# A change to a kernel

A Trainium2 kernel in raw Bass. Each change is traced through the code before it is run; then its result is given, and at the end why.

## The inputs

From the reference program:

~~~python
kernel_name = 'mk_lm_tower_d1_tok_ids1024_r4_37292a'
~~~

The reference program's inputs, by name, type and shape:

~~~text
x: int32 [4, 512]
L0_tok_coeff_weight: float32 [50257, 4]
L0_tok_base_embed_weight: float32 [4, 256]
L0_tok_lang_bias: float32 [4, 256]
L0_attn_w_qkv: float32 [256, 768]
L0_attn_w_proj: float32 [256, 256]
L0_ffn_rW1: float32 [256, 512]
L0_ffn_rb1: float32 [512]
L0_ffn_rW2: float32 [512, 4]
L0_ffn_rb2: float32 [4]
L0_ffn_We1: float32 [4, 256, 1024]
L0_ffn_be1: float32 [4, 1024]
L0_ffn_We2: float32 [4, 1024, 256]
L0_ffn_be2: float32 [4, 256]
~~~

## The kernel

This version passes the check below. Parts that the changes do not touch are left out, as marked.

~~~python
import numpy as np
import concourse.bass as bass
from concourse import mybir
F32, F32R, BF16, I32 = mybir.dt.float32, mybir.dt.float32r, mybir.dt.bfloat16, mybir.dt.int32
ALU, ACT, AX = mybir.AluOpType, mybir.ActivationFunctionType, mybir.AxisListType
P = 128
BATCH, SEQ, D = 4, 512, 256
NB = 4
HEADS, DH = 16, 16
E, HID, RHID = 4, 1024, 512
TB = SEQ // P
NT = BATCH * TB
KD = D // P
UNITS = 2 * BATCH
UH = 8
ROWS = P // UH
ZF = 4 * HEADS + NB
ZR = ZF + ZF // 2
EB, RB = HID // P, RHID // P
PT = 1280
EPS = 1e-5
SCALE_D, LANG = 16.0, 2
NEG = -1e30
KB_AT = {0: (0, 512), 1: (512, 896), 2: (1024, 1280), 3: (896, 1024)}
def attention_order():
    prep = lambda b: [[("soft", b)], [("mix", b), ("CT", b)], [("H", b, 0)], [("H", b, 1), ("rstd", b)],
                      [("keys", b), ("KT", b)], [("variants", b), ("QA", b, 0)], [("QA", b, 1)]]
    post = lambda b: [[("ZT", b)], [("ZF", b)], [("H2", b, 0)], [("H2", b, 1), ("rstd2", b)],
                      [("zab", b)], [("ZA", b, 0)], [("ZA", b, 1)]]
    order = [("BcT",), ("QKV",), ("Arep",)]
    for slot in prep(0):
        order += slot
    for u in range(UNITS + 1):
        side = [[] for _ in range(8)]
        if u == 0:
            side = [[("M",)], [("McT",)], [("fold", 0, 0)], [("fold", 1, 0)], [("fold", 1, 1)],
                    [], [("fold", 2, 0)], [("fold", 2, 1)]]
        if u % 2 and (u + 1) // 2 < BATCH:
            side = [[]] + prep((u + 1) // 2)
        if u % 2 == 0 and u >= 4:
            side = [[]] + post((u - 4) // 2)
        if u == 2:
            side[3] = [("w2", 0)]
        if u >= 1:
            order.append(("max", u - 1))
            side[0] = [("shift", u - 1)] + side[0]
        for qd in range(2):
            s = [("S", u, 10 * qd + k) for k in range(10)] if u < UNITS else [None] * 10
            t = [("T", u - 1, 6 * qd + x) for x in range(6)] if u >= 1 else [None] * 6
            q = 2 * (u - 1) + qd - 1
            v = [("PV", q, kb) for kb in range(4)] if q >= 0 else [None] * 4
            x = side[4 * qd:4 * qd + 4]
            row = [s[0], s[1], s[2], *x[0], v[0], t[0], s[3], v[1], t[1], s[4], *x[1], s[5], t[2], v[2], s[6], t[3],
                   *x[2], s[7], v[3], ("Zs", q // 4) if q >= 0 and q % 4 == 3 else None, t[4], s[8], *x[3], t[5], s[9]]
            order += [r for r in row if r]
    order += [("PV", 2 * UNITS - 1, kb) for kb in range(4)] + [("Zs", BATCH - 1)]
    for slot in post(BATCH - 1):
        order += slot
    return order
def ffn_order():
    order = []
    for c in range(BATCH):
        order += [("up", RB * c + b) for b in range(RB)]
        if c:
            order += [("logits", c - 1), ("LT", c - 1)]
    extra = {0: [("logits", BATCH - 1), ("LT", BATCH - 1)], 1: [("route",)], 6: [("w2", 1)]}
    for c in range(BATCH):
        for k, what in enumerate(("FZ", "FH", "FH")):
            extra.setdefault(8 * c + 4 + k, []).append((what, c) if what == "FZ" else (what, c, k - 1))
    for e in (2, 3):
        extra.setdefault(32 * (e - 1) + 4, []).append(("fold", e + 1, 0))
        extra.setdefault(32 * (e - 1) + 6, []).append(("fold", e + 1, 1))
        extra.setdefault(32 * (e - 1) + 14, []).append(("w2", e))
    n = E * BATCH * EB
    for j in range(n + 2):
        if j < n:
            order += [("up", RB * BATCH + j), ("split", j)]
        if j >= 2:
            order.append(("down", j - 2))
            if (j - 2) % EB == EB - 1:
                order.append(("combine", (j - 2) // EB))
        order += extra.get(j, [])
    return order
MISC = ("BcT", "QKV", "Arep", "CT", "H", "KT", "QA", "M", "McT", "fold", "shift", "ZT", "ZF", "H2", "ZA",
        "LT", "FZ", "FH")
def tower_kernel(nc, x, coeff_w, base_w, lang_w, w_qkv, w_proj, rW1, rb1, rW2, rb2, We1, be1, We2, be2, out):
    order = attention_order() + ffn_order()
    misc_at = {item: n for n, item in enumerate(i for i in order if i[0] in MISC)}
    at = [(nc.sbuf_base + 31) // 32 * 32]
    def place(name, shape, dt=F32, over=None):
        size = int(np.prod(shape[1:])) * (2 if dt == BF16 else 4)
        size = (size + 31) // 32 * 32
        here = at if over is None else over
        t = nc.alloc_sbuf_tensor_at(name, shape, dt, offset=here[0])
        here[0] += size
        return t
# ... lines 97 to 112 left out
    BcT = place("BcT", [P, KD, NB])
# ... lines 114 to 116 left out
    Arep = place("Arep", [P, 2, P])
    VBexp = place("VBexp", [P, 2, 2 * UH * NB])
    M2 = place("M2", [P, D])
    M2c = place("M2c", [P, D])
    McT = place("McT", [P, KD, ZF])
# ... lines 122 to 125 left out
    CP = place("CP", [P, TB, P])
# ... lines 127 to 130 left out
    rstd = place("rstd", [P, 2, TB])
    U = place("U", [P, TB, NB])
    KE = place("KE", [P, TB, ROWS])
# ... lines 134 to 139 left out
    nm = place("nm", [P, TB, UH])
    mexp = place("mexp", [P, TB, UH, ROWS])
    Zs = place("Zs", [P, SEQ])
    rec = place("rec", [P, TB, HEADS])
    Z = place("Z", [P, NT, P])
    ZTs = place("ZTs", [P, SEQ])
    bn = place("bn", [P, TB, 6])
    mv = place("mv", [P, TB, 2])
    rstd2 = place("rstd2", [P, 2, TB])
    Zr = place("Zr", [P, TB, ZF])
    zab = place("zab", [P, TB, 2, P])
    ZAB = place("ZAB", [P, 2, NT * P], F32R)
    raw1 = place("raw1", [P, KD, HID])
    rawr = place("rawr", [P, KD, RHID])
    flo = place("flo", [ZF, HID], F32R)
    W1 = [place(f"W1_{i}", [P, 2, EB, P], F32R) for i in range(2)]
    WR = place("WR", [P, 2, RB, P], F32R)
# ... lines 157 to 163 left out
    L = place("L", [P, NT, E])
# ... lines 165 to 170 left out
    UK = [place(f"UK{i}", [P, UH, SEQ], F32R) for i in range(2)]
    PQ = [place(f"PQ{i}", [P, 4, PT]) for i in range(2)]
# ... lines 173 to 179 left out
    LG = place("LG", [P, SEQ], over=over_p)
# ... lines 181 to 183 left out
    psS = nc.alloc_psum_tensor("psS", [P, 2, 512], F32)
    psT = nc.alloc_psum_tensor("psT", [P, 4, 512], F32)
    psV = nc.alloc_psum_tensor("psV", [P, 512], F32)
    psM = nc.alloc_psum_tensor("psM", [P, 512], F32)
    psM4 = psM[:, :].rearrange("p (t c) -> p t c", c=P)
    psM2 = psM[:, :].rearrange("p (t c) -> p t c", c=D)
    sem = lambda name: nc.alloc_semaphore(name)
# ... lines 191 to 199 left out
    misc_written, misc_read = sem("misc_written"), sem("misc_read")
    logit_shift, base_exp, coeff_ready = sem("logit_shift"), sem("base_exp"), sem("coeff_ready")
    rstd_ready, ke_ready, vst_ready = sem("rstd_ready"), sem("ke_ready"), sem("vst_ready")
    keys_ready, qh_ready = sem("keys_ready"), sem("qh_ready")
    s_ready, max_done, mexp_ready = sem("s_ready"), sem("max_done"), sem("mexp_ready")
    t_ready, exp_done, mask_done, pv_done = sem("t_ready"), sem("exp_done"), sem("mask_done"), sem("pv_done")
    zs_done, var2_ready, rstd2_ready, zab_ready = sem("zs_done"), sem("var2_ready"), sem("rstd2_ready"), sem("zab_ready")
    hi_ready, lo_ready = sem("hi_ready"), sem("lo_ready")
    w1_filled = [sem(f"w1_filled{f}") for f in range(E + 1)]
    w2_hi, w2_lo = sem("w2_hi"), sem("w2_lo")
    up_ready, gelu_done, logits_ready, lg_done = sem("up_ready"), sem("gelu_done"), sem("logits_ready"), sem("lg_done")
    rl_ready, rexp_done, w_ready = sem("rl_ready"), sem("rexp_done"), sem("w_ready")
    split_done, down_done, comb_done = sem("split_done"), sem("down_done"), sem("comb_done")
    stored = sem("stored")
    N_UP_R = RB * BATCH
    fold_before = {("fold", f, ch): n for n, (_, f, ch) in enumerate(i for i in misc_at if i[0] == "fold")}
    with nc.Block() as block:
        @block.sync
        def _(sp):
            with nc.allow_non_contiguous_dma("token ids by tile; small vectors"):
                sp.dma_start(idx[:, :], x.rearrange("b (t p) -> p (b t)", p=P)).then_inc(idx_in, 16)
# ... lines 221 to 229 left out
                sp.wait_ge(zeroed, 2)
                sp.dma_start(M2[ZF:ZF + E, :], be2).then_inc(be2_in, 16)
                sp.dma_start(rW2p[:, :, 0:E], rW2.rearrange("(p b) n -> p b n", b=RB)).then_inc(small_in, 16)
                sp.dma_start(b1r[:, :], rb1.rearrange("(p b) -> p b", b=RB)).then_inc(small_in, 16)
                sp.dma_start(b1e[:, :, :], be1.rearrange("e (p b) -> p e b", b=EB)).then_inc(small_in, 16)
# ... lines 235 to 261 left out
        def _(pool):
            links = [0]
            def link(ins):
                links[0] += 1
                ins.then_inc(pool_link, 1)
                pool.wait_ge(pool_link, links[0])
            pool.wait_ge(idx_in, 16)
            for b in range(BATCH):
# ... lines 270 to 287 left out
                g.affine_select(out=lo_rows8[:, :], in_=lo_rows8[:, :], compare_op=ALU.is_ge, fill=0.0,
                                base=3 * NB - 1, pattern=[[ROWS, UH]], channel_multiplier=-1).then_inc(consts, 1)
                link(g.memset(minus_half[:, :], -0.5))
                link(g.memset(ident_b[:, :], 0.0))
# ... lines 292 to 294 left out
                g.affine_select(out=neg_mask[:, :], in_=neg_mask[:, :], compare_op=ALU.is_ge, fill=NEG, base=0,
                                pattern=[[0, 2], [-1, P]], channel_multiplier=1).then_inc(consts, 1)
                link(g.memset(tri[:, :, :, :], 1.0))
                g.affine_select(out=tri[:, :, :, :], in_=tri[:, :, :, :], compare_op=ALU.is_ge, fill=0.0, base=-1,
                                pattern=[[0, NT], [1, E], [-1, E]], channel_multiplier=0).then_inc(consts, 1)
            def inverse_root(pair, src, scale):
                link(nc.gpsimd.tensor_scalar(pair[:, 0, :], src, scale, EPS, ALU.mult, ALU.add))
                return nc.gpsimd.tensor_tensor(pair[:, 1, :], pair[:, 0, :], minus_half[:, :], ALU.pow)
            for item in order:
                kind = item[0]
                if kind == "rstd":
                    b = item[1]
                    pool.wait_ge(misc_read, misc_at[("H", b, 1)] + 1)
                    if b:
                        pool.wait_ge(ke_ready, b)
                    inverse_root(rstd, sq[:, :], 1.0 / D).then_inc(rstd_ready, 1)
                elif kind == "rstd2":
                    b = item[1]
                    pool.wait_ge(var2_ready, b + 1)
                    inverse_root(rstd2, mv[:, :, 1], 1.0).then_inc(rstd2_ready, 1)
                elif kind == "variants":
                    b = item[1]
                    pool.wait_ge(misc_read, misc_at[("KT", b)] + 1)
                    if b >= 2:
                        pool.wait_ge(t_ready, 12 * 2 * (b - 1))
                    for h in range(UH):
                        nc.gpsimd.tensor_scalar(UK[b % 2][:, h, :], KTs[:, :], head_mask[:, h:h + 1], 1.0,
                                                ALU.mult, ALU.mult).then_inc(keys_ready, 1)
                elif kind == "T" and item[2] % 6 == 5:
                    q = 2 * item[1] + item[2] // 6
                    pool.wait_ge(exp_done, 6 * q + 6)
                    for kb in range(TB):
                        d = PQ[q % 2][:, :, KB_AT[kb][0]:KB_AT[kb][0] + P]
                        nc.gpsimd.affine_select(out=d, in_=d, compare_op=ALU.is_ge, fill=0.0, base=0,
                                                pattern=[[0, 4], [1, P]], channel_multiplier=-1
                                                ).then_inc(mask_done, 1)
                elif kind == "w2":
                    e = item[1]
                    pool.wait_ge(w2_hi, e + 1)
                    nc.gpsimd.tensor_tensor(W2[e % 2][:, 1, :, :], raw2[e % 2][:, :, :], W2[e % 2][:, 0, :, :].bitcast(F32),
                                            ALU.subtract).then_inc(w2_lo, 1)
        @block.tensor
        def _(pe):
            mm = nc.tensor.matmul
            def misc_begin(item):
                if misc_at[item]:
                    pe.wait_ge(misc_read, misc_at[item])
            def turn(src, rows, cols, n=TB):
                for t in range(n):
                    last = nc.tensor.transpose(psM[0:cols, P * t:P * t + rows], src(t), ident[0:rows, 0:rows])
                return last
            pe.wait_ge(consts, 1)
            for item in order:
# ... lines 348 to 378 left out
                elif kind == "fold":
# ... lines 380 to 386 left out
                    for k in range(KD):
                        last = mm(psM[0:ZF, :], McT[:, k, :], src[:, k, 512 * ch:512 * (ch + 1)],
                                  start=(k == 0), stop=(k == KD - 1))
                    last.then_inc(misc_written, 1)
                elif kind == "CT":
                    pe.wait_ge(coeff_ready, item[1] + 1)
                    turn(lambda t: CP[:, t, :], P, P).then_inc(misc_written, 1)
                elif kind == "H":
                    for t in range(2):
                        c0 = P * (2 * item[2] + t)
                        last = mm(psM2[:, t, :], CTs[:, c0:c0 + P], Bcr[:, :], start=True, stop=True)
                    last.then_inc(misc_written, 1)
                elif kind == "KT":
                    pe.wait_ge(ke_ready, item[1] + 1)
                    turn(lambda t: KE8[:, t, :, :].rearrange("p h r -> p (h r)"), P, P).then_inc(misc_written, 1)
                elif kind == "QA":
                    mm(psM[:, :], Arep[:, item[2], :], KTs[:, :], start=True, stop=True).then_inc(misc_written, 1)
                elif kind == "shift":
                    pe.wait_ge(mexp_ready, item[1] + 1)
                    turn(lambda t: mexp[:, t, :, :].rearrange("p h r -> p (h r)"), P, P).then_inc(misc_written, 1)
                elif kind == "ZT":
                    pe.wait_ge(zs_done, item[1] + 1)
                    turn(lambda t: Zs[:, P * t:P * (t + 1)], P, P).then_inc(misc_written, 1)
                elif kind == "ZF":
                    turn(lambda t: Z[:, TB * item[1] + t, :], P, P).then_inc(misc_written, 1)
                elif kind in ("H2", "FH"):
                    pe.wait_ge(be2_in, 16)
                    for t in range(2):
                        c0 = P * (2 * item[2] + t)
                        last = mm(psM2[:, t, :], ZTs[:, c0:c0 + P], M2[:, :], start=True, stop=True)
                    last.then_inc(misc_written, 1)
                elif kind == "ZA":
                    if item[2] == 0:
                        pe.wait_ge(zab_ready, item[1] + 1)
                    turn(lambda t: zab[:, t, item[2], 0:ZR], P, ZR).then_inc(misc_written, 1)
                elif kind == "S":
                    _, u, k = item
                    b, g = u // 2, u % 2
                    n = 20 * u + k
                    if k == 0:
                        pe.wait_ge(misc_read, misc_at[("QA", b, g)] + 1)
                        pe.wait_ge(keys_ready, UH * (b + 1))
                        if u == 0:
                            pe.wait_ge(consts, 4)
                    if n >= 2:
                        pe.wait_ge(max_done, n - 1)
                    ps = psS[:, n % 2, :]
                    h = 4 * (k // 10) + 0
                    h = 4 * (k // 10) + 2 * ((k % 10) // 5)
                    kk = k % 5
                    def score(cols, head, qb, width, start):
                        mm(cols, RQ1[g][:, P * qb:P * (qb + 1)], UK[b % 2][:, head, 0:width], start=start, stop=False,
                           skip_group_check=True)
                    if kk in (0, 2):
                        score(ps, h + kk // 2, 3, 512, True)
                        last = mm(ps[:, 384:512], ident_b[:, :], neg_mask[:, 0:P], start=False, stop=True,
                                  skip_group_check=True)
# ... lines 444 to 456 left out
                elif kind == "T":
# ... lines 458 to 460 left out
                    if k == 0:
                        pe.wait_ge(misc_read, misc_at[("shift", u)] + 1)
                    if n >= 2:
                        pe.wait_ge(exp_done, n - 1)
                    ps = psT[:, 2 * (n % 2):2 * (n % 2) + 2, :]
                    h = 4 * (k // 6) + 2 * ((k % 6) // 3)
                    def score(cols, head, kb, q0):
                        return mm(cols, UK[b % 2][:, head, P * kb:P * (kb + 1)], RQ2[g][:, q0:SEQ], start=True,
                                  stop=True, skip_group_check=True)
# ... lines 470 to 475 left out
                        score(ps[:, 0, 0:256], h, 2, 256)
                        last = score(ps[:, 0, 256:512], h + 1, 2, 256)
                    last.then_inc(t_ready, 1)
                elif kind == "PV":
                    _, q, kb = item
                    b, r = q // 4, q % 4
                    pe.wait_ge(mask_done, 4 * q + kb + 1)
                    if kb == 0:
                        pe.wait_ge(vst_ready, b + 1)
                        if r == 0 and b:
                            pe.wait_ge(zs_done, b)
                    c0, c1 = KB_AT[kb]
                    for j in range(4):
                        last = mm(psV[32 * j:32 * j + 32, P * kb:SEQ], Vst[b % 2][:, kb, 32 * r:32 * r + 32],
                                  PQ[q % 2][:, j, c0:c1], start=(r == 0 and kb == 0), stop=(r == 3 and kb == 3),
                                  skip_group_check=True)
                    if kb == TB - 1:
                        last.then_inc(pv_done, 1)
                elif kind == "up":
                    i = item[1]
                    if i == 0:
                        pe.wait_ge(max_done, 20 * UNITS)
                    if i < N_UP_R:
                        c, b, w = i // RB, i % RB, WR
                        if b == 0:
                            pe.wait_ge(misc_read, misc_at[("ZA", c, 1)] + 1)
                        if i == 0:
                            pe.wait_ge(w1_filled[0], 48)
# ... lines 504 to 515 left out
                elif kind == "logits":
                    c = item[1]
                    pe.wait_ge(gelu_done, RB * (c + 1))
                    if c == 0:
                        pe.wait_ge(small_in, 64)
# ... lines 521 to 553 left out
        def _(act):
            A = nc.scalar.activation
            def out_of_misc(item, dst, src):
                act.wait_ge(misc_written, misc_at[item] + 1)
                A(dst, src, ACT.Copy).then_inc(misc_read, 1)
            for item in order:
# ... lines 560 to 580 left out
                elif kind == "fold":
                    _, f, ch = item
                    n = fold_before[item]
                    act.wait_ge(misc_written, misc_at[item] + 1)
                    if f >= 3 and ch == 0:
                        act.wait_ge(up_ready, N_UP_R + BATCH * EB * (f - 2))
                    nb = RB if f == 0 else EB
                    dst = WR if f == 0 else W1[(f - 1) % 2]
                    np_ = 512 // nb
                    A(dst[0:ZF, 0, :, np_ * ch:np_ * (ch + 1)],
                      psM[0:ZF, :].rearrange("z (p b) -> z b p", b=nb), ACT.Copy).then_inc(hi_ready, 1)
                elif kind == "T":
                    _, u, k = item
                    n, q = 12 * u + k, 2 * u + k // 6
                    act.wait_ge(t_ready, n + 1)
                    if k % 6 == 0 and q >= 2:
                        act.wait_ge(pv_done, q - 1)
                    j = 2 * ((k % 6) // 3)
                    ps = psT[:, 2 * (n % 2):2 * (n % 2) + 2, :]
                    if k % 3 < 2:
                        A(PQ[q % 2][:, j + k % 3, 0:1024], ps.rearrange("p n c -> p (n c)"), ACT.Exp
                          ).then_inc(exp_done, 1)
                    else:
                        A(PQ[q % 2][:, j:j + 2, 1024:PT], ps[:, 0, :].rearrange("p (n c) -> p n c", c=256), ACT.Exp
                          ).then_inc(exp_done, 1)
                elif kind in ("ZF", "FZ"):
                    out_of_misc(item, ZTs[:, :], psM[:, :])
                elif kind == "ZA":
                    out_of_misc(item, ZAB[0:ZR, item[2], SEQ * item[1]:SEQ * (item[1] + 1)], psM[0:ZR, :])
                elif kind == "FH":
                    t0 = TB * item[1] + 2 * item[2]
                    if item[1] == 0 and item[2] == 0:
                        act.wait_ge(t_ready, 12 * UNITS)
                    out_of_misc(item, acc[:, t0:t0 + 2, :], psM2[:, :, :])
                elif kind == "up":
                    i = item[1]
                    act.wait_ge(up_ready, i + 1)
                    if i == 0:
                        act.wait_ge(pv_done, 2 * UNITS)
                        act.wait_ge(small_in, 64)
                    if i < N_UP_R:
                        c, b = i // RB, i % RB
                        if c >= 2 and b == 0:
                            act.wait_ge(logits_ready, c - 1)
                        A(rh[c % 2][:, b, :], psS[:, i % 2, :], ACT.Gelu, bias=b1r[:, b:b + 1]).then_inc(gelu_done, 1)
                    else:
                        j = i - N_UP_R
                        e, b = j // (BATCH * EB), j % EB
                        if j >= 2:
                            act.wait_ge(split_done, j - 1)
                        A(hbuf[j % 2][:, :], psS[:, i % 2, :], ACT.Gelu, bias=b1e[:, e, b:b + 1]).then_inc(gelu_done, 1)
                elif kind == "route":
# ... lines 633 to 635 left out
        def _(dve):
            v = nc.vector
            links = [0]
            def link(ins):
                links[0] += 1
                ins.then_inc(dve_link, 1)
                dve.wait_ge(dve_link, links[0])
            def bc(ap, shape):
                return ap.broadcast_to(shape)
            v.memset(M2[:, :], 0.0).then_inc(zeroed, 1)
            v.memset(rW2p[:, :, :], 0.0).then_inc(zeroed, 1)
            v.memset(Bcr[:, :], 0.0).then_inc(zeroed, 1)
# ... lines 648 to 651 left out
            for p0 in (0, 4 * HEADS):
# ... lines 653 to 656 left out
                link(v.scalar_tensor_tensor(dst, rows_b[r, 0, :], SCALE_D, rows_b[r, 1, :], ALU.mult, ALU.add))
            def centre(dst, src, rows):
                link(v.tensor_reduce(stat[0:rows, 0:1], src, AX.X, ALU.add))
                link(v.tensor_scalar(stat[0:rows, 1:2], stat[0:rows, 0:1], 1.0 / D, None, ALU.mult))
                return v.tensor_scalar(dst, src, stat[0:rows, 1:2], None, ALU.subtract)
            centre(Bcr[0:NB, :], Bcr[0:NB, :], NB).then_inc(bases_ready, 1)
            dve.wait_ge(bases_ready, 1)
            v.memset(QBpad[:, :, :], 0.0).then_inc(bases_ready, 1)
            v.memset(KBexp[:, :, :, :], 0.0)
            v.memset(mexp[:, :, :, :], 0.0)
            v.memset(Z[:, :, :], 0.0)
            v.memset(Vst[0][:, :, :], 0.0)
            v.memset(Vst[1][:, :, :], 0.0)
            link(v.memset(KE[:, :, 3 * NB:3 * NB + 2], 1.0))
            for i in range(2):
# ... lines 672 to 674 left out
            link(v.tensor_reduce(neg_lo_rows[:, :], lo_rows8[:, :], AX.X, ALU.add, negate=True))
            def misc_wait(item):
                dve.wait_ge(misc_written, misc_at[item] + 1)
            for item in order:
                kind = item[0]
                if kind == "BcT":
                    misc_wait(item)
                    v.tensor_copy(BcT[:, :, :], psM[:, 0:2 * P].rearrange("p (k c) -> p k c", c=P)[:, :, 0:NB]
                                  ).then_inc(misc_read, 1)
                elif kind == "QKV":
                    misc_wait(item)
                    v.tensor_copy(qkvb[:, :, :], psM[:, 0:6 * NB].rearrange("p (j n) -> p j n", n=NB)
                                  ).then_inc(misc_read, 1)
                    dve.wait_ge(misc_read, misc_at[item] + 1)
                    for g in range(2):
                        v.tensor_copy(QBpad[:, g, 0:NB], qkvb[:, g, :])
# ... lines 691 to 740 left out
                elif kind == "mix":
# ... lines 742 to 747 left out
                    if b:
                        dve.wait_ge(misc_written, misc_at[("CT", b - 1)] + 1)
                    v.tensor_tensor(CP[:, :, 0:NB], soft_x[:, :, :], inv, ALU.mult).then_inc(coeff_ready, 1)
                elif kind == "keys":
# ... lines 752 to 760 left out
                    link(v.tensor_copy(KE[:, :, 2 * NB:3 * NB], KE[:, :, 0:NB]))
                    if b:
                        dve.wait_ge(misc_written, misc_at[("KT", b - 1)] + 1)
                    v.tensor_copy(KE8[:, :, :, :],
                                  bc(KE[:, :, :].rearrange("p t (o r) -> p t o r", o=1), [P, TB, UH, ROWS])
                                  ).then_inc(ke_ready, 1)
                    if b >= 2:
                        dve.wait_ge(pv_done, 4 * (b - 1))
                    v.tensor_copy(Vst[b % 2][:, :, :].rearrange("p t (r s) -> p t r s", s=40)[:, :, :, 0:NB],
                                  bc(U[:, :, :].rearrange("p t (o n) -> p t o n", o=1), [P, TB, 4, NB])
                                  ).then_inc(vst_ready, 1)
                elif kind == "QA":
                    b, g = item[1:]
# ... lines 774 to 777 left out
                    v.scalar_tensor_tensor(RQ1[g][:, :], RQh[:, :].bitcast(F32), neg_lo_rows[:, :], psM[:, :],
                                           ALU.mult, ALU.add).then_inc(misc_read, 1)
                elif kind == "S":
                    _, u, k = item
# ... lines 782 to 789 left out
                    else:
                        dst = m[:, h:h + 2, 8:10]
                        src = psS[:, n % 2, :].rearrange("p (a n c) -> p a n c", a=2, c=P)
                    v.tensor_reduce(dst, src, AX.X, ALU.max).then_inc(max_done, 1)
                elif kind == "max":
                    u = item[1]
# ... lines 796 to 802 left out
                    if u:
                        dve.wait_ge(misc_written, misc_at[("shift", u - 1)] + 1)
                    hi = mexp[:, :, :, 3 * NB]
                    link(v.tensor_copy(hi.bitcast(F32R), nm[:, :, :]))
                    v.tensor_tensor(mexp[:, :, :, 3 * NB + 1], nm[:, :, :], hi, ALU.subtract).then_inc(mexp_ready, 1)
                elif kind == "shift":
                    u = item[1]
                    g = u % 2
                    misc_wait(item)
                    if u >= 2:
                        dve.wait_ge(t_ready, 12 * (u - 1))
                    v.tensor_tensor(RQ2[g][:, :], RQ1[g][:, :].bitcast(F32), psM[:, :], ALU.add
                                    ).then_inc(misc_read, 1)
                elif kind == "Zs":
                    b = item[1]
                    dve.wait_ge(pv_done, 4 * (b + 1))
                    if b:
                        dve.wait_ge(misc_written, misc_at[("ZT", b - 1)] + 1)
                    v.tensor_copy(Zs[:, :], psV[:, :]).then_inc(zs_done, 1)
                elif kind == "ZT":
                    b = item[1]
                    misc_wait(item)
                    link(v.reciprocal(rec[:, :, :], psM[:, :].rearrange("p (t h e) -> p t h e", t=TB, e=8)[:, :, :, NB]))
                    for t in range(TB):
                        last = v.tensor_tensor(
                            Z[:, TB * b + t, 0:4 * HEADS].rearrange("p (r j n) -> p j r n", j=4, n=NB),
                            psM4[:, t, :].rearrange("p (j r e) -> p j r e", j=4, e=8)[:, :, :, 0:NB],
                            bc(rec[:, t, :].rearrange("p (j r o) -> p j r o", j=4, o=1), [P, 4, 4, NB]), ALU.mult)
                    last.then_inc(misc_read, 1)
                elif kind == "H2":
                    b, half = item[1:]
                    misc_wait(item)
                    for t in range(2):
                        last = v.bn_stats(bn[:, 2 * half + t, :], psM2[:, t, :])
                    last.then_inc(misc_read, 1)
                elif kind == "rstd2":
                    b = item[1]
                    dve.wait_ge(misc_read, misc_at[("H2", b, 1)] + 1)
                    if b:
                        dve.wait_ge(rstd2_ready, b)
                    for t in range(TB):
                        last = v.bn_aggr(mv[:, t, :], bn[:, t, :])
                    last.then_inc(var2_ready, 1)
                elif kind == "zab":
                    b = item[1]
                    dve.wait_ge(rstd2_ready, b + 1)
                    link(v.tensor_tensor(Zr[:, :, :], Z[:, TB * b:TB * (b + 1), 0:ZF],
                                         bc(rstd2[:, 1, :].rearrange("p (t o) -> p t o", o=1), [P, TB, ZF]), ALU.mult))
                    if b:
                        dve.wait_ge(misc_written, misc_at[("ZA", b - 1, 1)] + 1)
                    half = ZF // 2
                    link(v.tensor_copy(zab[:, :, 0, 0:ZF].bitcast(F32R), Zr[:, :, :]))
                    v.tensor_copy(zab[:, :, 0, ZF:ZR], zab[:, :, 0, 0:half])
                    v.tensor_copy(zab[:, :, 1, ZF:ZR], zab[:, :, 0, half:ZF])
                    v.tensor_tensor(zab[:, :, 1, 0:ZF], Zr[:, :, :], zab[:, :, 0, 0:ZF], ALU.subtract
                                    ).then_inc(zab_ready, 1)
                elif kind == "w2":
                    e = item[1]
                    dve.wait_ge(raw2_in, 16 * (e + 1))
                    if e == 1:
                        dve.wait_ge(t_ready, 12 * UNITS)
                    if e >= 2:
                        dve.wait_ge(down_done, BATCH * EB * (e - 1))
                    v.tensor_copy(W2[e % 2][:, 0, :, :], raw2[e % 2][:, :, :]).then_inc(w2_hi, 1)
                elif kind == "logits":
# ... lines 868 to 924 left out
_INS = ["x", "L0_tok_coeff_weight", "L0_tok_base_embed_weight", "L0_tok_lang_bias", "L0_attn_w_qkv", "L0_attn_w_proj",
        "L0_ffn_rW1", "L0_ffn_rb1", "L0_ffn_rW2", "L0_ffn_rb2", "L0_ffn_We1", "L0_ffn_be1", "L0_ffn_We2", "L0_ffn_be2"]
def kernel(**inputs):
# ... lines 928 to 931 left out
    for name in _INS:
        a = np.ascontiguousarray(inputs[name])
        arrays[f"in_{name}"] = a
        args.append(nc.dram_tensor(f"in_{name}", a.shape, mybir.dt.from_np(a.dtype), kind="ExternalInput").ap())
    out = nc.dram_tensor("out", (BATCH, SEQ, D), F32, kind="ExternalOutput").ap()
# ... lines 937 to 940 left out
~~~

## The check

Each version is built for the chip and then run in the instruction-level simulator with its race detector on. The run must end, and the outputs must be finite and agree with the reference within bounds. A version can fail by a data race, a semaphore race, a deadlock, NaN or inf, wrong values, a read of memory that it has not written, or a refusal by the build. The simulator fills memory that was never written with NaN and refuses most reads of bytes that still belong to an earlier tile.

## Change 1, to the kernel above

~~~diff
--- before.py
+++ after.py
@@ -21,70 +21,62 @@
 EPS = 1e-5
 SCALE_D, LANG = 16.0, 2
 NEG = -1e30
+PV_ORDER = (0, 1, 3, 2)
 KB_AT = {0: (0, 512), 1: (512, 896), 2: (1024, 1280), 3: (896, 1024)}
-def attention_order():
-    prep = lambda b: [[("soft", b)], [("mix", b), ("CT", b)], [("H", b, 0)], [("H", b, 1), ("rstd", b)],
-                      [("keys", b), ("KT", b)], [("variants", b), ("QA", b, 0)], [("QA", b, 1)]]
-    post = lambda b: [[("ZT", b)], [("ZF", b)], [("H2", b, 0)], [("H2", b, 1), ("rstd2", b)],
-                      [("zab", b)], [("ZA", b, 0)], [("ZA", b, 1)]]
-    order = [("BcT",), ("QKV",), ("Arep",)]
-    for slot in prep(0):
-        order += slot
-    for u in range(UNITS + 1):
-        side = [[] for _ in range(8)]
-        if u == 0:
-            side = [[("M",)], [("McT",)], [("fold", 0, 0)], [("fold", 1, 0)], [("fold", 1, 1)],
-                    [], [("fold", 2, 0)], [("fold", 2, 1)]]
-        if u % 2 and (u + 1) // 2 < BATCH:
-            side = [[]] + prep((u + 1) // 2)
-        if u % 2 == 0 and u >= 4:
-            side = [[]] + post((u - 4) // 2)
-        if u == 2:
-            side[3] = [("w2", 0)]
-        if u >= 1:
-            order.append(("max", u - 1))
-            side[0] = [("shift", u - 1)] + side[0]
-        for qd in range(2):
-            s = [("S", u, 10 * qd + k) for k in range(10)] if u < UNITS else [None] * 10
-            t = [("T", u - 1, 6 * qd + x) for x in range(6)] if u >= 1 else [None] * 6
-            q = 2 * (u - 1) + qd - 1
-            v = [("PV", q, kb) for kb in range(4)] if q >= 0 else [None] * 4
-            x = side[4 * qd:4 * qd + 4]
-            row = [s[0], s[1], s[2], *x[0], v[0], t[0], s[3], v[1], t[1], s[4], *x[1], s[5], t[2], v[2], s[6], t[3],
-                   *x[2], s[7], v[3], ("Zs", q // 4) if q >= 0 and q % 4 == 3 else None, t[4], s[8], *x[3], t[5], s[9]]
-            order += [r for r in row if r]
-    order += [("PV", 2 * UNITS - 1, kb) for kb in range(4)] + [("Zs", BATCH - 1)]
-    for slot in post(BATCH - 1):
-        order += slot
-    return order
-def ffn_order():
-    order = []
+def step_order():
+    at = []
+    def put(when, *item):
+        at.append((when, len(at), item))
+    put(-60, "BcT"), put(-59, "QKV"), put(-58, "Arep")
+    put(2, "M"), put(5, "McT")
+    put(8, "fold", 0, 0), put(10, "fold", 1, 0), put(12, "fold", 1, 1), put(15, "fold", 2, 0), put(17, "fold", 2, 1)
+    put(30, "w2", 0)
+    for b in range(BATCH):
+        t0 = 40 * b
+        put(t0 - 38, "soft", b), put(t0 - 34, "mix", b), put(t0 - 32, "CT", b)
+        put(t0 - 30, "H", b, 0), put(t0 - 28, "H", b, 1), put(t0 - 27, "rstd", b)
+        put(t0 - 22, "keys", b), put(t0 - 18, "KT", b)
+        put(t0 - 13.5, "variants", b)
+        put(t0 - 12, "QA", b, 0)
+        put(t0 + 6, "QA", b, 1)
+        put(t0 + 5, "values", b)
+    for u in range(UNITS):
+        for k in range(20):
+            put(20 * u + k, "S", u, k)
+        put(20 * u + 20 - 0.1, "max", u)
+        put(20 * u + 22.5, "shift", u)
+        for k in range(12):
+            put(20 * u + 26 + k * 20 / 12, "T", u, k)
+    for q in range(2 * UNITS):
+        for n, kb in enumerate(PV_ORDER):
+            put(10 * q + 38 + 2 * n, "PV", q, kb)
+    for b in range(BATCH):
+        t0 = 40 * b
+        put(t0 + 74.5, "Zs", b), put(t0 + 78, "ZT", b), put(t0 + 82, "ZF", b), put(t0 + 86, "H2", b, 0)
+        put(t0 + 88, "H2", b, 1), put(t0 + 89, "rstd2", b), put(t0 + 94, "zab", b)
+        put(t0 + 98, "ZA", b, 0), put(t0 + 100, "ZA", b, 1)
     for c in range(BATCH):
-        order += [("up", RB * c + b) for b in range(RB)]
-        if c:
-            order += [("logits", c - 1), ("LT", c - 1)]
-    extra = {0: [("logits", BATCH - 1), ("LT", BATCH - 1)], 1: [("route",)], 6: [("w2", 1)]}
+        for b in range(RB):
+            put(195 + 8 * c + 1.5 * b, "up", RB * c + b)
+        put(195 + 8 * c + 9, "logits", c), put(195 + 8 * c + 10, "LT", c)
+    t0, n = 226, E * BATCH * EB
+    for j in range(n):
+        put(t0 + j, "up", RB * BATCH + j), put(t0 + j + 0.1, "split", j), put(t0 + j + 2.2, "down", j)
+        if j % EB == EB - 1:
+            put(t0 + j + 2.3, "combine", j // EB)
+    put(t0 + 1.5, "route")
     for c in range(BATCH):
-        for k, what in enumerate(("FZ", "FH", "FH")):
-            extra.setdefault(8 * c + 4 + k, []).append((what, c) if what == "FZ" else (what, c, k - 1))
+        for k, what in enumerate((("FZ", c), ("FH", c, 0), ("FH", c, 1))):
+            put(t0 + 8 * c + 4.5 + k, *what)
+    put(t0 + 6.5, "w2", 1)
     for e in (2, 3):
-        extra.setdefault(32 * (e - 1) + 4, []).append(("fold", e + 1, 0))
-        extra.setdefault(32 * (e - 1) + 6, []).append(("fold", e + 1, 1))
-        extra.setdefault(32 * (e - 1) + 14, []).append(("w2", e))
-    n = E * BATCH * EB
-    for j in range(n + 2):
-        if j < n:
-            order += [("up", RB * BATCH + j), ("split", j)]
-        if j >= 2:
-            order.append(("down", j - 2))
-            if (j - 2) % EB == EB - 1:
-                order.append(("combine", (j - 2) // EB))
-        order += extra.get(j, [])
-    return order
+        put(t0 + 32 * (e - 1) + 4.5, "fold", e + 1, 0), put(t0 + 32 * (e - 1) + 6.5, "fold", e + 1, 1)
+        put(t0 + 32 * (e - 1) + 14.5, "w2", e)
+    return [item for _, _, item in sorted(at)]
 MISC = ("BcT", "QKV", "Arep", "CT", "H", "KT", "QA", "M", "McT", "fold", "shift", "ZT", "ZF", "H2", "ZA",
         "LT", "FZ", "FH")
 def tower_kernel(nc, x, coeff_w, base_w, lang_w, w_qkv, w_proj, rW1, rb1, rW2, rb2, We1, be1, We2, be2, out):
-    order = attention_order() + ffn_order()
+    order = step_order()
     misc_at = {item: n for n, item in enumerate(i for i in order if i[0] in MISC)}
     at = [(nc.sbuf_base + 31) // 32 * 32]
     def place(name, shape, dt=F32, over=None):
@@ -143,8 +135,7 @@
     rec = place("rec", [P, TB, HEADS])
     Z = place("Z", [P, NT, P])
     ZTs = place("ZTs", [P, SEQ])
-    bn = place("bn", [P, TB, 6])
-    mv = place("mv", [P, TB, 2])
+    sq2 = place("sq2", [P, TB])
     rstd2 = place("rstd2", [P, 2, TB])
     Zr = place("Zr", [P, TB, ZF])
     zab = place("zab", [P, TB, 2, P])
@@ -203,7 +194,7 @@
     keys_ready, qh_ready = sem("keys_ready"), sem("qh_ready")
     s_ready, max_done, mexp_ready = sem("s_ready"), sem("max_done"), sem("mexp_ready")
     t_ready, exp_done, mask_done, pv_done = sem("t_ready"), sem("exp_done"), sem("mask_done"), sem("pv_done")
-    zs_done, var2_ready, rstd2_ready, zab_ready = sem("zs_done"), sem("var2_ready"), sem("rstd2_ready"), sem("zab_ready")
+    zs_done, rstd2_ready, zab_ready = sem("zs_done"), sem("rstd2_ready"), sem("zab_ready")
     hi_ready, lo_ready = sem("hi_ready"), sem("lo_ready")
     w1_filled = [sem(f"w1_filled{f}") for f in range(E + 1)]
     w2_hi, w2_lo = sem("w2_hi"), sem("w2_lo")
@@ -310,8 +301,10 @@
                     inverse_root(rstd, sq[:, :], 1.0 / D).then_inc(rstd_ready, 1)
                 elif kind == "rstd2":
                     b = item[1]
-                    pool.wait_ge(var2_ready, b + 1)
-                    inverse_root(rstd2, mv[:, :, 1], 1.0).then_inc(rstd2_ready, 1)
+                    pool.wait_ge(misc_read, misc_at[("H2", b, 1)] + 1)
+                    if b:
+                        pool.wait_ge(zab_ready, b)
+                    inverse_root(rstd2, sq2[:, :], 1.0 / D).then_inc(rstd2_ready, 1)
                 elif kind == "variants":
                     b = item[1]
                     pool.wait_ge(misc_read, misc_at[("KT", b)] + 1)
@@ -320,13 +313,14 @@
                     for h in range(UH):
                         nc.gpsimd.tensor_scalar(UK[b % 2][:, h, :], KTs[:, :], head_mask[:, h:h + 1], 1.0,
                                                 ALU.mult, ALU.mult).then_inc(keys_ready, 1)
-                elif kind == "T" and item[2] % 6 == 5:
-                    q = 2 * item[1] + item[2] // 6
-                    pool.wait_ge(exp_done, 6 * q + 6)
-                    for kb in range(TB):
-                        d = PQ[q % 2][:, :, KB_AT[kb][0]:KB_AT[kb][0] + P]
+                elif kind == "T" and item[2] % 3:
+                    _, u, k = item
+                    q, j = 2 * u + k // 6, 2 * ((k % 6) // 3)
+                    pool.wait_ge(exp_done, 12 * u + k + 1)
+                    for kb in PV_ORDER[:3] if k % 3 == 1 else PV_ORDER[3:]:
+                        d = PQ[q % 2][:, j:j + 2, KB_AT[kb][0]:KB_AT[kb][0] + P]
                         nc.gpsimd.affine_select(out=d, in_=d, compare_op=ALU.is_ge, fill=0.0, base=0,
-                                                pattern=[[0, 4], [1, P]], channel_multiplier=-1
+                                                pattern=[[0, 2], [1, P]], channel_multiplier=-1
                                                 ).then_inc(mask_done, 1)
                 elif kind == "w2":
                     e = item[1]
@@ -413,7 +407,7 @@
                     pe.wait_ge(be2_in, 16)
                     for t in range(2):
                         c0 = P * (2 * item[2] + t)
-                        last = mm(psM2[:, t, :], ZTs[:, c0:c0 + P], M2[:, :], start=True, stop=True)
+                        last = mm(psM2[:, t, :], ZTs[:, c0:c0 + P], (M2c if kind == "H2" else M2)[:, :], start=True, stop=True)
                     last.then_inc(misc_written, 1)
                 elif kind == "ZA":
                     if item[2] == 0:
@@ -425,15 +419,15 @@
                     n = 20 * u + k
                     if k == 0:
                         pe.wait_ge(misc_read, misc_at[("QA", b, g)] + 1)
-                        pe.wait_ge(keys_ready, UH * (b + 1))
                         if u == 0:
                             pe.wait_ge(consts, 4)
                     if n >= 2:
                         pe.wait_ge(max_done, n - 1)
                     ps = psS[:, n % 2, :]
-                    h = 4 * (k // 10) + 0
                     h = 4 * (k // 10) + 2 * ((k % 10) // 5)
                     kk = k % 5
+                    if g == 0:
+                        pe.wait_ge(keys_ready, UH * b + min(h + 1 + kk // 2, h + 2))
                     def score(cols, head, qb, width, start):
                         mm(cols, RQ1[g][:, P * qb:P * (qb + 1)], UK[b % 2][:, head, 0:width], start=start, stop=False,
                            skip_group_check=True)
@@ -479,7 +473,8 @@
                 elif kind == "PV":
                     _, q, kb = item
                     b, r = q // 4, q % 4
-                    pe.wait_ge(mask_done, 4 * q + kb + 1)
+                    n = PV_ORDER.index(kb)
+                    pe.wait_ge(mask_done, 8 * q + 4 + n + 1)
                     if kb == 0:
                         pe.wait_ge(vst_ready, b + 1)
                         if r == 0 and b:
@@ -487,9 +482,9 @@
                     c0, c1 = KB_AT[kb]
                     for j in range(4):
                         last = mm(psV[32 * j:32 * j + 32, P * kb:SEQ], Vst[b % 2][:, kb, 32 * r:32 * r + 32],
-                                  PQ[q % 2][:, j, c0:c1], start=(r == 0 and kb == 0), stop=(r == 3 and kb == 3),
+                                  PQ[q % 2][:, j, c0:c1], start=(r == 0 and kb == 0), stop=(r == 3 and n == 3),
                                   skip_group_check=True)
-                    if kb == TB - 1:
+                    if n == 3:
                         last.then_inc(pv_done, 1)
                 elif kind == "up":
                     i = item[1]
@@ -603,6 +598,20 @@
                     else:
                         A(PQ[q % 2][:, j:j + 2, 1024:PT], ps[:, 0, :].rearrange("p (n c) -> p n c", c=256), ACT.Exp
                           ).then_inc(exp_done, 1)
+                elif kind == "Zs":
+                    b = item[1]
+                    act.wait_ge(pv_done, 4 * (b + 1))
+                    if b:
+                        act.wait_ge(misc_written, misc_at[("ZT", b - 1)] + 1)
+                    A(Zs[:, :], psV[:, :], ACT.Copy).then_inc(zs_done, 1)
+                elif kind == "H2":
+                    act.wait_ge(misc_written, misc_at[item] + 1)
+                    if item[1] and item[2] == 0:
+                        act.wait_ge(rstd2_ready, item[1])
+                    for t in range(2):
+                        last = A(psM2[:, t, :], psM2[:, t, :], ACT.Square,
+                                 accum_out=sq2[:, 2 * item[2] + t:2 * item[2] + t + 1])
+                    last.then_inc(misc_read, 1)
                 elif kind in ("ZF", "FZ"):
                     out_of_misc(item, ZTs[:, :], psM[:, :])
                 elif kind == "ZA":
@@ -662,6 +671,7 @@
             centre(Bcr[0:NB, :], Bcr[0:NB, :], NB).then_inc(bases_ready, 1)
             dve.wait_ge(bases_ready, 1)
             v.memset(QBpad[:, :, :], 0.0).then_inc(bases_ready, 1)
+            v.memset(M2c[:, :], 0.0)
             v.memset(KBexp[:, :, :, :], 0.0)
             v.memset(mexp[:, :, :, :], 0.0)
             v.memset(Z[:, :, :], 0.0)
@@ -764,6 +774,8 @@
                     v.tensor_copy(KE8[:, :, :, :],
                                   bc(KE[:, :, :].rearrange("p t (o r) -> p t o r", o=1), [P, TB, UH, ROWS])
                                   ).then_inc(ke_ready, 1)
+                elif kind == "values":
+                    b = item[1]
                     if b >= 2:
                         dve.wait_ge(pv_done, 4 * (b - 1))
                     v.tensor_copy(Vst[b % 2][:, :, :].rearrange("p t (r s) -> p t r s", s=40)[:, :, :, 0:NB],
@@ -813,12 +825,6 @@
                         dve.wait_ge(t_ready, 12 * (u - 1))
                     v.tensor_tensor(RQ2[g][:, :], RQ1[g][:, :].bitcast(F32), psM[:, :], ALU.add
                                     ).then_inc(misc_read, 1)
-                elif kind == "Zs":
-                    b = item[1]
-                    dve.wait_ge(pv_done, 4 * (b + 1))
-                    if b:
-                        dve.wait_ge(misc_written, misc_at[("ZT", b - 1)] + 1)
-                    v.tensor_copy(Zs[:, :], psV[:, :]).then_inc(zs_done, 1)
                 elif kind == "ZT":
                     b = item[1]
                     misc_wait(item)
@@ -829,20 +835,6 @@
                             psM4[:, t, :].rearrange("p (j r e) -> p j r e", j=4, e=8)[:, :, :, 0:NB],
                             bc(rec[:, t, :].rearrange("p (j r o) -> p j r o", j=4, o=1), [P, 4, 4, NB]), ALU.mult)
                     last.then_inc(misc_read, 1)
-                elif kind == "H2":
-                    b, half = item[1:]
-                    misc_wait(item)
-                    for t in range(2):
-                        last = v.bn_stats(bn[:, 2 * half + t, :], psM2[:, t, :])
-                    last.then_inc(misc_read, 1)
-                elif kind == "rstd2":
-                    b = item[1]
-                    dve.wait_ge(misc_read, misc_at[("H2", b, 1)] + 1)
-                    if b:
-                        dve.wait_ge(rstd2_ready, b)
-                    for t in range(TB):
-                        last = v.bn_aggr(mv[:, t, :], bn[:, t, :])
-                    last.then_inc(var2_ready, 1)
                 elif kind == "zab":
                     b = item[1]
                     dve.wait_ge(rstd2_ready, b + 1)
~~~

### Trace

1. The diff in order.
 - `PV_ORDER` is added, and `step_order()` replaces both order functions; it fixes the order of items on Pool, PE, ACT and DVE and the `misc_at` indices.
 - `bn` and `mv` go, `sq2` [P, TB] comes, and the semaphore `var2_ready` goes.
 - Pool `rstd2` reads `sq2`, waiting on `misc_read` and `zab_ready`.
 - Pool masks work on `PQ` row pairs after T steps with k%3 of 1 or 2, with 8 `mask_done` per q.
 - H2 multiplies by `M2c`.
 - S waits on `keys_ready` per head.
 - PV uses `PV_ORDER` for waits, stop and `pv_done`.
 - ACT takes `Zs` and H2 (Square into `psM2`, `accum_out` to `sq2`).
 - DVE gains a memset of `M2c` and a separate `values` item, and loses Zs, H2 and rstd2.

2. Masks. For u=0, k=1, Pool waits `exp_done` 2 and masks kb 0, 1, 3 on rows 0:2. These start at columns 0, 512 and 896, all inside 0:1024, which exps k=0 and 1 wrote. At k=2 it waits for 3 and masks column 1024. The second half repeats this on rows 2:4, so q=0 ends at 8. PV waits `8 * q + 4 + n + 1`: 5, 6, 7, 8 for kb 0, 1, 3, 2 at q=0, and 125 to 128 at q=15. Each value lies in the second half's run, after the first half's same block. Each Q7 core works in order, and an instruction completes only when all cores have, so counts follow issue. This closes.

3. PV. kb 0 remains first, so `start=(r == 0 and kb == 0)` covers columns 0:512 before the partial ones. `pv_done` moves to n==3, the true last step. ACT's wait `pv_done, q - 1` before reusing `PQ[q % 2]` therefore still covers PV of q-2.

4. Keys. At b=0, S k=0 waits 1, k=2 waits h+2=2, and k=19 (h=6, kk=4) waits min(9, 8)=8. The g=1 unit follows on PE after that full wait. Can `KTs` be overwritten by KT(b+1) while Pool still reads it? KT(b+1) sits at 40b+22 in PE's order, after S(2b,19) at 40b+19 has waited for all 8 variants. Closed by that wait.

5. Moved QA. QA(b,1) is at 40b+6. S of unit 2b-1, the previous reader of `RQ1[1]` on PE, ends at 40b-1, and shift(2b-1) on DVE is at 40b+2.5. S(2b+1,0) at 40b+20 waits for its `misc_read`. For g=0, QA is at 40b-12, after shift(2b-2) at 40b-17.5. Both orders hold.

6. Values. `Vst` copies from `U` at 40b+5; mix(b+1) is at 40b+6 and keys(b+1) at 40b+18. The lines writing `U` are left out; a write in either of those follows the read in DVE order. `vst_ready` arrives before PV 4b at 40b+38. For b=2, `pv_done` 4 comes from PV q=3, which ends at 74, before 85.

7. H2 on ACT. Square reads and writes fp32 in PSUM, which ScalarE may do. `sq2` columns 0 to 3 are filled by the two halves, and Pool waits for the second half's `misc_read`. ACT's wait `rstd2_ready, item[1]` guards reuse of `sq2`, and Pool's `zab_ready, b` guards `rstd2`. The DVE waits on `var2_ready` go with the removed block. The memset fills `M2c` before the M item; the write of its ZF rows is in left-out lines, and `McT` already depended on it. Zero rows beyond ZF meet zero columns of `Z`.

8. Zs on ACT. It waits `pv_done` 4(b+1) and the earlier ZT; PE's r==0 wait on `zs_done` protects `psV`. At b=0, PV q=3 ends at 74 and Zs is at 74.5, so ACT does not stand in front of the exps that PV needs.

9. The joint between attention and FFN is now sorted by time rather than concatenated. PE waits, for the first block of each c: `if b == 0: pe.wait_ge(misc_read, misc_at[("ZA", c, 1)] + 1)`. Does each ZA(c,1) precede that up in PE's list?
 - `put(195 + 8 * c + 1.5 * b, "up", RB * c + b)` with RB=512//128=4 gives block starts 195, 203, 211, 219.
 - `put(t0 + 98, "ZA", b, 0), put(t0 + 100, "ZA", b, 1)` with t0=40b gives ZA(b,1) at 100, 140, 180, 220.
 - c=0: 100 before 195. c=1: 140 before 203. c=2: 180 before 211. c=3: 220 comes after 219.

10. Following c=3. Sorted around it: ZA(3,0) at 218, `("up", 12)` at 219, ZA(3,1) and logits(2) at 220, LT(2) at 221. PE reaches up 12, which has i=12, c=3, b=0, and waits for `misc_at[("ZA", 3, 1)] + 1`. Can other misc items supply the missing count? `misc_at` numbers items in list order, so the value counts ZA(3,1) itself. Only items before it, at most `misc_at[("ZA", 3, 1)]` of them, can have been written by PE and read. The next item is ZA(3,1), whose transposes PE issues only after the wait passes. ACT increments `misc_read` for it only after `misc_written` from those transposes. The count is short by exactly one for ever.

11. Could PE reorder past this? The Trainium skill describes only LDWEIGHTS being pulled ahead within PE's queue; matmuls start and complete in program order. The PE transpose for ZA sits behind a wait in the same instruction stream, so nothing frees it. In the old order, `attention_order() + ffn_order()` put every ZA ahead of every up, so the wait was harmless there.

12. Weighing. The masks, keys, PV counts and `sq2` hand-offs hold on the printed lines. The up/ZA inversion for the last batch is certain on every schedule: PE stops at up 12 and ACT stops waiting for `up_ready`, so the run cannot end. No earlier race or illegal operand was found. The forecast is a deadlock.

Verdict before the run: it deadlocks (chance of passing: 2 in 100).

### Result

The version deadlocked.

~~~text
DeadlockException: Deadlock detected!
simulate(): machine quiescent with 8 timeline(s) still parked — deadlock:
  Core 0: PE waits for ACT, ACT waits for PE.
  Core 0: PE is stuck at I-2286 (EventSemaphore, just before kernel.py:508): misc_read (Sem119) is 67 and must be >= 68. ACT I-4847 (Activation, kernel.py:553) would add 1, but comes 2 instructions after I-4844, where ACT is stuck; 18 more instructions would add to it.
  Core 0: ACT is stuck at I-4844 (EventSemaphore, just before kernel.py:634): up_ready (Sem147) is 12 and must be >= 13. PE I-2288 (Matmult, kernel.py:508) would add 1, but comes 2 instructions after I-2286, where PE is stuck; 131 more instructions would add to it.
  Core 0: PL is stuck at I-553 (TensorTensor, kernel.py:328): w2_hi (Sem145) is 1 and must be >= 2. DVE I-6066 (TensorCopy, kernel.py:858) would add 1, but comes 40 instructions after I-5996, where DVE is stuck; 2 more instructions would add to it.
  Core 0: DVE is stuck at I-5996 (EventSemaphore, just before kernel.py:864): logits_ready (Sem149) is 2 and must be >= 3. PE I-2298 (Matmult, kernel.py:518) would add 1, but comes 10 instructions after I-2286, where PE is stuck; 1 more instruction would add to it.
  Core 0: SP is stuck at I-179 (DMACopy, kernel.py:246): down_done (Sem155) is 0 and must be >= 32. PE I-2343 (Matmult, kernel.py:545) would add 1, but comes 45 instructions after I-2286, where PE is stuck; 127 more instructions would add to it.
~~~

## Trying a fix

Steps 9 and 10 found this: PE waits for `misc_read` 68 at 67; ACT stands at `up_ready` 12, needing 13. `ZA` must precede time 219. The same slip puts `route`, 227.5, before `logits` and `LT` of batch 3, 228 and 229; they move too.

~~~diff
--- before.py
+++ after.py
@@ -55,9 +55,9 @@
         put(t0 + 74.5, "Zs", b), put(t0 + 78, "ZT", b), put(t0 + 82, "ZF", b), put(t0 + 86, "H2", b, 0)
         put(t0 + 88, "H2", b, 1), put(t0 + 89, "rstd2", b), put(t0 + 94, "zab", b)
-        put(t0 + 98, "ZA", b, 0), put(t0 + 100, "ZA", b, 1)
+        put(t0 + 96, "ZA", b, 0), put(t0 + 98, "ZA", b, 1)
     for c in range(BATCH):
         for b in range(RB):
             put(195 + 8 * c + 1.5 * b, "up", RB * c + b)
-        put(195 + 8 * c + 9, "logits", c), put(195 + 8 * c + 10, "LT", c)
+        put(195 + 8 * c + 7.8, "logits", c), put(195 + 8 * c + 7.9, "LT", c)
     t0, n = 226, E * BATCH * EB
     for j in range(n):
~~~

ZA(3,1) falls at 218, before up 12 at 219, and ZA(3,0) at 216 still follows zab at 214. LT(3) at 226.9 lies between up 16 and `route`, as in the old order. The relative order of the misc items is unchanged. The remaining risk is in left-out waits for `logits`, now ahead of the next up block, and in the FFN tail, which the stopped run never reached. A pass is likely. Chance of passing: 85 in 100.

The patched version passed the check.

The run now ends and passes; the patched version was not run on a chip. The earlier ZA stamps cure the cycle. That `route` before LT(3) did harm rests on left-out lines, and no run tested that hunk alone. It moves `logits` for every c though c=3 alone needed it, giving up the overlap of `logits(c)` with the next up block. Later stamps for the block of up 12 to 15 and for `route` would restore the same two orders.

## Why change 1 failed

A wait on a count can end only if the increment it lacks stands in front of it, or behind nothing that depends on it, in every engine's program order. The rule comes from the code's program order plus the message. `attention_order() + ffn_order()` put every ZA before every up. A chip would hang too: the Trainium skill's page on hangs names unsatisfiable semaphore waits as a cause.

The trace in hindsight. The forecast was right, by the true cause. Steps 9 and 10 decided it.

Step 7 is false in "The DVE waits on `var2_ready` go with the removed block": the wait was Pool's, `pool.wait_ge(var2_ready, b + 1)`, and DVE incremented it; the DVE waits removed with H2 and `rstd2` were on `misc_written`, `misc_read` and `rstd2_ready`.

Steps 6 and 7 rest on left-out lines for the writers of `U` and `M2c`. The trace did not notice `route` standing before LT(3).

The patched version passes with the masks, keys, PV counts, `values` and `sq2` path unchanged, so the simulator accepts those.

To carry over. When separate phases that all engines walk are merged into one list sorted by time stamps, compute for every batch, not only the first, the stamp of each wait and of the item that satisfies it. It is enough that the satisfying item always comes first in the list. Where it comes later, check that on no engine it stands behind anything that depends on that wait.
